# A change to a kernel

A Trainium2 kernel in Tile for eight cores. Each change is traced through the code before it is run; then its result is given, and at the end why.

## The inputs

From the reference program:

~~~python
kernel_name = 'mk_adj_preln_d4_adj_r2_ac5eaf'
~~~

The reference program's inputs, by name, type and shape, before any split over the cores:

~~~text
x: bfloat16 [128, 128, 128]
adj: bfloat16 [128, 128]
L0_gnn_Wg0: bfloat16 [128, 128]
L0_gnn_bg0: bfloat16 [128]
L0_gnn_Wg1: bfloat16 [128, 128]
L0_gnn_bg1: bfloat16 [128]
L0_gnn_Wih: bfloat16 [4, 512, 128]
L0_gnn_Whh: bfloat16 [4, 512, 128]
L0_gnn_bih: bfloat16 [4, 512]
L0_gnn_bhh: bfloat16 [4, 512]
L1_gnn_W1: bfloat16 [128, 128]
L1_gnn_b1: bfloat16 [128]
L1_gnn_W2: bfloat16 [128, 128]
L1_gnn_b2: bfloat16 [128]
L2_gnn_W1: bfloat16 [256, 128]
L2_gnn_b1: bfloat16 [256]
L2_gnn_g1: bfloat16 [256]
L2_gnn_be1: bfloat16 [256]
L2_gnn_W2: bfloat16 [128, 256]
L2_gnn_b2: bfloat16 [128]
L2_gnn_g2: bfloat16 [128]
L2_gnn_be2: bfloat16 [128]
L3_gnn_W1: bfloat16 [128, 256]
L3_gnn_W2: bfloat16 [256, 512]
L3_gnn_W3: bfloat16 [512, 128]
~~~

## The kernel

This version passes the check below. Parts that the changes do not touch are left out, as marked.

~~~python
import numpy as np
from concourse import mybir
F32=mybir.dt.float32; BF16=mybir.dt.bfloat16; I32=mybir.dt.int32
A=mybir.AluOpType; AF=mybir.ActivationFunctionType; AX=mybir.AxisListType
N=128
SC=4.0
F=64
J=16
LAG=2
SHAPES={"cols":([N,64],F32),"lam":([N,F],F32),"SG":([N,64],F32),"e":([N,N+1],F32),"IE":([N,2,N],F32),"BM":([N,2,N],F32),
    "PH":([N,16,2,18],F32),"ST":([N,2,8,2],F32),"Ncf":([N,F],F32),"Nc":([N,F+1],BF16),"iotab":([N,N],BF16),
    "Xn":([N,64],F32),"RS":([N,64],F32),"half":([N,8],F32),
    "lf_W0":([1,2,16],F32),"lf_W1":([1,2,16],F32),"lf_TH":([1,2,16],F32),"lf_FL":([1,1],F32)}
class Eig:
    def __init__(s, tc, pool, psum, adj):
        nc=s.nc=tc.nc; s.tc=tc; s.pool=pool; s.psum=psum
        s.held={}
        def T(n,sh=[N,N],d=F32):
            if n in s.held: return s.held[n]
            t=s.pool.tile(sh,d,name=n)
            return t
        s.T=T
        s.I=T("I"); s.shift=T("shift"); s.iota=T("iota"); s.pts=T("pts",[N,F])
        s.adjb=T("adjb",[N,N],BF16)
        nc.sync.dma_start(s.adjb[:],adj[:,:])
        pl=nc.gpsimd; v=nc.vector
        s.fz=T("fz",[N,512],BF16); v.memset(s.fz[:],0.0)
        rel=T("rel"); fl=dict(allow_small_or_imprecise_dtypes=True)
        pl.iota(rel[:],[[1,N]],base=0,channel_multiplier=-1,**fl)
        v.tensor_scalar(s.I[:],rel[:],0.0,None,A.is_equal)
        s.Ib=T("Ib",[N,N],BF16); v.tensor_scalar(s.Ib[:],rel[:],0.0,None,A.is_equal)
        pl.iota(s.pts[:],[[1,F]],base=0,channel_multiplier=F,**fl)
        pl.iota(s.iota[:],[[1,N]],base=0,channel_multiplier=0,**fl)
        s.pix=T("pix",[N,2]); pl.iota(s.pix[:],[[0,2]],base=0,channel_multiplier=1,**fl)
        v.tensor_scalar(s.shift[:],rel[:],1.0,None,A.is_equal)
    def filler(s,n):
        ft=s.P('fil')
        for a in n: s.mm(ft[:,0:a],s.Ib[:],s.fz[:,0:a])
    def hold(s,names):
        for n in names:
            sh,d=SHAPES.get(n,([N,N],F32)); s.held[n]=s.pool.tile(sh,d,name=n)
    def P(s,tag,n=N):
        return s.psum.tile([N,512],F32,name=tag,tag=tag)
    def mm(s,out,l,r,start=True,stop=True): s.nc.tensor.matmul(out,l,r,start=start,stop=stop)
    def bc(s,ap): return ap.broadcast_to([N,N])
    def setup(s):
        nc=s.nc; v=nc.vector; T=s.T
        s.a=T("a"); v.tensor_copy(s.a[:],s.adjb[:])
        s.filler([512]*9)
        pt=s.P("psA"); nc.tensor.transpose(pt[:,0:N],s.a[:],s.I[:])
        s.filler([512]*5)
        s.at=T("at"); v.tensor_copy(s.at[:],pt[:,0:N])
        c=s.c=T("cols",[N,64]); v.memset(c[:],0.0)
        v.reduce_sum(c[:,0:1],s.a[:],axis=AX.X); v.reduce_sum(c[:,1:2],s.at[:],axis=AX.X)
        jk=s.jk=T("jk")
        v.scalar_tensor_tensor(jk[:],s.a[:],1.0,s.I[:],A.mult,A.mult,accum_out=c[:,2:3])
        deg=c[:,3:4]
        v.tensor_tensor(deg,c[:,0:1],c[:,1:2],A.add); v.tensor_tensor(deg,deg,c[:,2:3],A.subtract)
        v.tensor_scalar(c[:,4:5],deg,1e-30,None,A.max)
        nc.scalar.activation(c[:,5:6],c[:,4:5],AF.Sqrt)
        v.reciprocal(c[:,6:7],c[:,5:6])
        v.tensor_tensor(c[:,9:10],c[:,6:7],c[:,6:7],A.mult); v.tensor_scalar(c[:,9:10],c[:,9:10],c[:,4:5],-0.5,A.mult,A.mult)
        v.scalar_tensor_tensor(c[:,6:7],c[:,9:10],1.5,c[:,6:7],A.add,A.mult)
        v.tensor_scalar(c[:,7:8],deg,0.0,None,A.is_gt)
        di=c[:,8:9]; v.tensor_tensor(di,c[:,6:7],c[:,7:8],A.mult)
        ps=s.P("psB"); s.mm(ps[:,0:N],s.bc(di),s.I[:])
        t=T("As");
        v.tensor_tensor(t[:],s.a[:],s.at[:],A.add)
        v.tensor_scalar(jk[:],s.I[:],deg,2.0,A.mult,A.mult)
        v.tensor_tensor(t[:],jk[:],t[:],A.subtract)
        v.tensor_scalar(t[:],t[:],di,0.5*SC,A.mult,A.mult)
        v.tensor_tensor(t[:],t[:],ps[:,0:N],A.mult)
        v.scalar_tensor_tensor(t[:],s.I[:],-SC,t[:],A.mult,A.add)
        s.As=t
        v.tensor_reduce(c[:,10:11],t[:],AX.X,A.add,apply_absolute_value=True)
        v.scalar_tensor_tensor(jk[:],t[:],1.0,s.I[:],A.mult,A.mult,accum_out=c[:,11:12])
        v.tensor_reduce(c[:,12:13],c[:,11:12],AX.X,A.add,apply_absolute_value=True)
        v.tensor_tensor(c[:,12:13],c[:,10:11],c[:,12:13],A.subtract)
        v.tensor_tensor(c[:,13:14],c[:,11:12],c[:,12:13],A.add)
        v.tensor_tensor(c[:,14:15],c[:,11:12],c[:,12:13],A.subtract)
        ps=s.P("psC"); s.mm(ps[:,0:N],s.bc(c[:,13:14]),s.I[:]); s.mm(ps[:,N:2*N],s.bc(c[:,14:15]),s.I[:])
        v.tensor_reduce(c[:,15:16],ps[:,0:N],AX.X,A.max)
        v.tensor_reduce(c[:,16:17],ps[:,N:2*N],AX.X,A.min)
        v.tensor_tensor(c[:,17:18],c[:,15:16],c[:,16:17],A.subtract)
        v.tensor_scalar(c[:,18:19],c[:,17:18],1.002/(N*F),None,A.mult)
        s.h=c[:,18:19]
        v.tensor_scalar(c[:,19:20],c[:,17:18],-0.001,None,A.mult)
        v.tensor_tensor(c[:,20:21],c[:,16:17],c[:,19:20],A.add); s.lo=c[:,20:21]
        s.lam=T("lam",[N,F]); v.tensor_scalar(s.lam[:],s.pts[:],s.h,s.lo,A.mult,A.add)
    def lanczos(s, steps=N, sturm=True, fill=None, burst=8, hook=None):
        nc=s.nc; v=nc.vector; T=s.T; tc=s.tc; ac=nc.scalar
        X=s.X=T("X"); R=s.R=T("R"); N2=s.N2=T("N2"); gam=s.gam=T("gam"); e2=s.e2=T("e2"); s.ne2=T("ne2")
        W2=128 if sturm else 1
        fill=((),(),(),(512,384),(256,)) if sturm else (((384,),(384,),(128,),(512,512,512)) if hook else ((256,),(256,),(256,),(512,384)))
        BT=T("BT"); sm=T("lsm",[N,16]); jk=T("ljk")
# ... lines 96 to 100 left out
        def filler(n):
            for a in n: s.mm(ft[:,0:a],Ib[:],fz[:,0:a])
# ... lines 103 to 110 left out
        def st_u(k):
            pk=p[k%3]
            if k%32==0 and k>0:
                pm=p[(k+2)%3]
                v.tensor_tensor(pm[:],pm[:],psc2[:],A.mult)
                v.tensor_tensor(pk[:],pk[:],psc2[:],A.mult)
            v.scalar_tensor_tensor(us[k%2][:],s.lam[:],gam[:,k:k+1],pk[:],A.subtract,A.mult)
            if k>0: ac.activation(v1[k%2][:],p[(k+2)%3][:],AF.Copy,scale=e2[:,k:k+1])
# ... lines 119 to 132 left out
        def st_c(k):
            ch=k//8; sg=sgn[ch%2]
            (v if ch==15 else nc.gpsimd).tensor_tensor(prod[:],sg[:,0:8*F],sg[:,F:9*F],A.mult)
        def st_m(k):
            ch=k//8
            for j in range(8): s.mm(cnt[:,0:F],Ib[:],prod[:,j*F:(j+1)*F],start=(ch==0 and j==0),stop=(ch==15 and j==7))
        STADD=v
        with tc.manual_schedule(engines={mybir.EngineType.PE,mybir.EngineType.DVE}):
          for k in range(steps):
            x=X[:,k:k+1]; r=R[:,k:k+1]; n2=N2[:,k:k+1]; resc=k%8==7; o=8*(k%2)
# ... lines 143 to 185 left out
    def neg(s,steps): s.nc.vector.tensor_scalar(s.ne2[:,0:steps],s.e2[:,0:steps],-1.0,None,A.mult)
    def counts(s):
        s.nc.vector.tensor_copy(s.T("Ncf",[N,F])[:],s.cntps[:,0:F])
    def bprep(s):
        nc=s.nc; v=nc.vector; T=s.T
        s.Nc=T("Nc",[N,F+1],BF16); v.tensor_copy(s.Nc[:,F:F+1],s.pix[:,0:1])
        s.iotab=T("iotab",[N,N],BF16); nc.gpsimd.tensor_copy(s.iotab[:],s.iota[:])
    def bins(s):
        nc=s.nc; v=nc.vector; T=s.T; c=s.c
# ... lines 195 to 199 left out
        H=T("bH",[N,N],BF16)
# ... lines 201 to 207 left out
    def vprep(s):
# ... lines 209 to 216 left out
        S=s.S=8; L=s.L=16
# ... lines 218 to 220 left out
    def vecs(s):
        nc=s.nc; v=nc.vector; T=s.T; c=s.c; S=s.S; L=s.L; PH=s.PH; ST=s.ST; e=s.e
        D=T("D"); v.tensor_scalar(D[:],s.gam[:],s.l0,-1.0,A.subtract,A.mult)
        C=T("C",[N,2,N])
# ... lines 225 to 232 left out
        M=T("vM",[N,2*S,2,2]); mx=T("vmx",[N,2*S]);
        v.tensor_reduce(mx[:],PH[:,:,:,L:L+2],AX.XY,A.max,apply_absolute_value=True)
        v.reciprocal(mx[:],mx[:])
        v.tensor_tensor(M[:],PH[:,:,:,L+1:L-1:-1],mx[:].unsqueeze(2).unsqueeze(3).broadcast_to([N,2*S,2,2]),A.mult)
# ... lines 237 to 247 left out
        R=T("vR",[N,2,N]); Rv=R[:].rearrange("p d (s l) -> p (d s) l",l=L)
# ... lines 249 to 273 left out
        QT=s.QT=T("QT"); v.tensor_copy(QT[:],xt[:,0:N])
# ... lines 275 to 278 left out
        ZT=T("ZT"); v.tensor_copy(ZT[:],pz[:,0:N])
# ... lines 280 to 282 left out
    def gaps(s,lam,it):
        nc=s.nc; v=nc.vector
        LR=s.LR=s.T("LR%d"%it); W=s.W=s.T("Wg%d"%it)
        pc=s.P("fil"); s.mm(pc[:,0:N],s.bc(lam),s.I[:])
        nc.scalar.copy(LR[:],pc[:,0:N])
        v.scalar_tensor_tensor(W[:],LR[:],lam,s.I[:],A.subtract,A.add)
        v.reciprocal(W[:],W[:])
        nc.gpsimd.tensor_tensor(W[:],W[:],s.I[:],A.subtract)
    def refine(s,it):
# ... lines 292 to 310 left out
        if it==0: s.gaps(c[:,38:39],1)
    def raw(s,pack):
        nc=s.nc; v=nc.vector; c=s.c; T=s.T
        qt=s.QT
        sel=T("sel",[N,4])
        for i,cc in enumerate((64,32,16)): nc.gpsimd.tensor_tensor(sel[:,i:i+1],s.I[:,cc-1:cc],s.I[:,cc:cc+1],A.add)
        nc.gpsimd.tensor_copy(sel[:,3:4],s.I[:,0:1])
        ps=s.P("psD"); s.mm(ps[:,0:4],qt[:],sel[:])
# ... lines 319 to 325 left out
        m=T("smk",[N,4])
        for i,cc in ((0,64),(1,32),(2,16)):
            v.tensor_scalar(w[:,4+i:5+i],sq[:,i:i+1],s.ne2[:,cc:cc+1],-1.0/1.136e-13,A.mult,A.mult)
        v.tensor_scalar(m[:,0:3],w[:,4:7],w[:,2:3],None,A.is_gt); v.memset(m[:,3:4],1.0)
        v.tensor_scalar(w[:,8:11],m[:,0:3],-1.0,1.0,A.mult,A.add)
# ... lines 331 to 338 left out
        v.tensor_scalar(sq[:,3:4],sq[:,3:4],-1.0,None,A.add)
        v.tensor_tensor(pack[:,N:N+4],sq[:],m[:],A.mult)
        v.tensor_copy(pack[:,0:N],s.UT[:])
class Tracker:
    def __init__(s,e):
        s.e=e; nc=s.nc=e.nc; v=nc.vector; T=e.T
        s.G=T("G"); s.Xn=T("Xn",[N,64]); s.RS=T("RS",[N,64]); s.trk=T("trk",[N,16*8]); s.half=T("half",[N,1])
        v.tensor_copy(s.G[:],e.I[:]); v.memset(e.SG[:],0.0); v.memset(s.half[:],0.5); v.memset(e.SG[:,0:1],1.0); v.memset(s.trk[:,0:1],-2e-6)
    def pe(s,k):
        k-=1
        if k<1: return
        s.pg=s.e.P("x5"); s.e.mm(s.pg[:,0:N-k],s.e.bc(s.Xn[:,k:k+1]),s.G[:,k:])
    def a(s,k):
# ... lines 352 to 357 left out
        G=s.G; q=s.Xn[:,k:k+1]; m=N-k; pg=s.pg; al=pg[:,0:1]
        t=s.trk[:,16*(k%8):16*(k%8)+16]; tl=s.trk[:,16*((k-1)%8):16*((k-1)%8)+1]
        v.tensor_scalar(t[:,1:2],al,tl,2.0,A.is_ge,A.mult)
        v.tensor_scalar(t[:,2:3],t[:,1:2],-1.0,None,A.add)
        v.tensor_scalar(e.SG[:,k:k+1],t[:,1:2],-1.0,1.0,A.mult,A.add)
        v.tensor_scalar(t[:,0:1],t[:,1:2],2e-6,-2e-6,A.mult,A.add)
        v.tensor_scalar(t[:,3:4],al,t[:,2:3],1.0,A.mult,A.add)
        v.scalar_tensor_tensor(t[:,5:6],G[:,k:k+1],t[:,2:3],q,A.mult,A.add)
    def b(s,k):
        e=s.e; v=s.nc.vector; k-=1
        if k<1: return
        G=s.G; m=N-k; t=s.trk[:,16*(k%8):16*(k%8)+16]; pg=s.pg
        v.reciprocal(t[:,4:5],t[:,3:4])
        v.tensor_scalar(t[:,6:7],t[:,5:6],t[:,4:5],-1.0,A.mult,A.mult)
        v.scalar_tensor_tensor(G[:,k+1:],pg[:,1:m],t[:,6:7],G[:,k+1:],A.mult,A.add)
class Leaf:
    n=16; ITERS=30
    fresh=True
    def __init__(s,e): s.e=e; s.nc=e.nc; s.T=e.T
    def again(s): s.fresh=True
    def prep(s):
        e=s.e; nc=s.nc; v=nc.vector; T=s.T; n=s.n
        d=s.d=T("lf_d",[N,n]); b=s.b=T("lf_b",[N,n]); c=s.c=T("lf_c",[N,16])
        s.ne=e.ne2
        nc.scalar.activation(b[:],e.ne2[:,1:n+1],AF.Sqrt,scale=-1.0)
        v.tensor_scalar(d[:],e.gam[:,0:n],SC,None,A.add)
        v.tensor_tensor(d[:,n-1:n],d[:,n-1:n],b[:,n-1:n],A.subtract)
        lam=T("lf_lam",[N,F]); v.tensor_scalar(lam[:],e.lam[:],SC,None,A.add)
        p=[T("lf_p%d"%i,[N,F]) for i in range(3)]; u=T("lf_u",[N,F])
        sg=T("lf_sg",[N,(n+1)*F],BF16)
        v.memset(p[2][:],0.0); v.memset(p[0][:],1.0); v.memset(sg[:,0:F],1.0)
        for k in range(n):
            pk=p[k%3]; pm=p[(k+2)%3]; pn=p[(k+1)%3]
            v.scalar_tensor_tensor(u[:],lam[:],d[:,k:k+1],pk[:],A.subtract,A.mult)
            v.scalar_tensor_tensor(pn[:],pm[:],s.ne[:,k:k+1],u[:],A.mult,A.add)
            nc.scalar.activation(sg[:,(k+1)*F:(k+2)*F],pn[:],AF.Sign)
        pr=T("lf_pr",[N,n*F],BF16)
        v.tensor_tensor(pr[:],sg[:,0:n*F],sg[:,F:(n+1)*F],A.mult)
        ct=T("lf_ct",[N,F]); v.tensor_reduce(ct[:],pr[:].rearrange("p (a f) -> p f a",f=F),AX.X,A.add)
        le=T("lf_le",[N,n]); tmp=T("lf_tmp",[N,F])
        for j in range(n):
            v.tensor_scalar(tmp[:],ct[:],float(2*j-n),0.0,A.is_le,A.add,accum_out=le[:,j:j+1])
        on=T("lf_on",[N,1]); v.memset(on[:],1.0)
        ps=e.P("psA"); s.e.mm(ps[0:n,0:1],le[:],on[:])
        th=s.th=T("lf_th",[n,1])
        v.tensor_scalar(th[:],ps[0:n,0:1],-0.5,e.h[0:n,:],A.add,A.mult)
        v.tensor_scalar(th[:],th[:],e.lo[0:n,:],SC,A.add,A.add)
        s.th0=T("lf_th0",[n,1]); v.tensor_copy(s.th0[:],th[:]); s.le=le
        for it in range(2): s.twist(it)
        z=s.z; I=e.I[0:n,0:n]
        s.W=[T("lf_W%d"%i,[1,2,n]) for i in range(2)]; s.TH=T("lf_TH",[1,2,n])
        ps=e.P("psB")
        e.mm(ps[0:1,0:n],z[:,n-1:n],I); e.mm(ps[0:1,n:2*n],z[:,0:1],I); e.mm(ps[0:1,2*n:3*n],th[:],I); e.mm(ps[0:1,3*n:4*n],th[:],I)
        v.tensor_copy(s.W[0][:].rearrange("p a b -> p (a b)"),ps[0:1,0:2*n]); v.tensor_copy(s.TH[:].rearrange("p a b -> p (a b)"),ps[0:1,2*n:4*n])
        s.FL=T("lf_FL",[1,1]); v.memset(s.FL[:],1.0)
    def twist(s,it):
        e=s.e; nc=s.nc; v=nc.vector; n=s.n
        if it==0:
            for nm in ("D","qf","qb","rf","rb","g","g2","zf","zb","z","aU","bD"): setattr(s,nm,s.T("lf_"+nm+"_",[n,n]))
            v.memset(s.aU[:,n-1:n],0.0); v.memset(s.bD[:,0:1],0.0)
        D,qf,qb,rf,rb,g,g2,zf,zb,z,aU,bD=(getattr(s,k)[:] for k in ("D","qf","qb","rf","rb","g","g2","zf","zb","z","aU","bD"))
# ... lines 419 to 427 left out
        v.tensor_scalar(g2,g,-1.0,None,A.mult); v.tensor_tensor(g2,g,g2,A.max)
        v.scalar_tensor_tensor(g2,e.iota[0:n,0:n],1e-9,g2,A.mult,A.add)
        v.tensor_reduce(c[:,0:1],g2,AX.X,A.min)
        v.tensor_scalar(g2,g2,c[:,0:1],None,A.is_equal)
        v.scalar_tensor_tensor(g,g,1.0,g2,A.mult,A.mult,accum_out=c[:,1:2])
# ... lines 433 to 437 left out
        v.scalar_tensor_tensor(g,z,1.0,z,A.mult,A.mult,accum_out=c[:,2:3])
# ... lines 439 to 443 left out
    def iterate(s,it,pool=False):
        nc=s.nc; v=nc.vector; n=s.n
        if s.fresh:
            s.fresh=False
            s.SQ=s.T("lf_SQ",[1,4,n]); s.S=s.T("lf_S",[1,64]); s.V=s.T("lf_V",[1,10,n])
        SQ=s.SQ; S=s.S; V=s.V; W=s.W[it%2]; Wo=s.W[(it+1)%2]; TH=s.TH; th=TH[:,0,:]
        o=32*(it%2); sc=lambda i,j=1: S[:,o+i:o+i+j]
        w=W[:,0,:]; vv=V[:,0,:]; a=sc(6); d1=sc(7)
        v.tensor_tensor(SQ[:,0:2,:],W[:],W[:],A.mult)
        v.tensor_reduce(sc(25),w,AX.X,A.max,apply_absolute_value=True)
        v.tensor_tensor(SQ[:,2:4,:],SQ[:,0:2,:],TH[:],A.mult)
        v.tensor_reduce(sc(20),SQ[:,0,:],AX.X,A.max)
        v.tensor_reduce(sc(0,4),SQ[:],AX.X,A.add)
        v.reciprocal(sc(4,2),sc(0,2))
        v.reciprocal(sc(26),sc(25))
        v.tensor_tensor(sc(6,2),sc(2,2),sc(4,2),A.mult)
        v.scalar_tensor_tensor(vv,th,a,w,A.subtract,A.mult)
        v.tensor_scalar(V[:,6,:],SQ[:,0,:],sc(20),None,A.is_lt)
        v.tensor_tensor(sc(24),d1,a,A.subtract)
        v.scalar_tensor_tensor(V[:,1,:],vv,1.0,vv,A.mult,A.mult,accum_out=sc(8))
        v.tensor_scalar(sc(8),sc(8),1e-36,None,A.max)
        v.scalar_tensor_tensor(V[:,2,:],V[:,1,:],1.0,th,A.mult,A.mult,accum_out=sc(9))
        v.reciprocal(sc(10),sc(8))
        v.scalar_tensor_tensor(V[:,8,:],V[:,1,:],sc(4),V[:,6,:],A.mult,A.mult,accum_out=sc(14))
        v.tensor_tensor(sc(11),sc(8),sc(4),A.mult)
        v.tensor_tensor(sc(12),sc(9),sc(10),A.mult)
        v.tensor_scalar(sc(16),sc(11),4.0,None,A.mult)
        v.tensor_tensor(sc(15),sc(12),a,A.subtract)
        v.scalar_tensor_tensor(sc(13),sc(12),float(np.float32(5.9604645e-8)**2),a,A.mult,A.mult)
        v.tensor_tensor(sc(18),sc(15),sc(15),A.mult)
        v.tensor_tensor(sc(14),sc(14),sc(13),A.is_le)
        if pool:
            nc.gpsimd.memset(sc(17),0.5)
            nc.gpsimd.tensor_tensor(sc(18),sc(18),sc(16),A.add); nc.gpsimd.tensor_tensor(sc(17),sc(18),sc(17),A.pow)
        else: nc.scalar.activation(sc(17),sc(18),AF.Sqrt,bias=sc(16))
        v.tensor_scalar(sc(19),sc(15),0.0,0.5,A.is_ge,A.subtract)
        v.scalar_tensor_tensor(sc(21),sc(15),-1.0,sc(15),A.mult,A.max)
        v.tensor_scalar(sc(22),sc(14),-1e8,1e8,A.mult,A.add)
        v.scalar_tensor_tensor(sc(19),sc(16),sc(22),sc(19),A.mult,A.mult)
        v.tensor_tensor(sc(21),sc(17),sc(21),A.add)
        v.tensor_scalar(V[:,2,:],th,a,sc(22),A.subtract,A.mult)
        v.tensor_scalar(V[:,8,:],vv,sc(14),1e8,A.mult,A.mult)
        v.reciprocal(sc(23),sc(21))
        v.scalar_tensor_tensor(V[:,8,:],w,sc(22),V[:,8,:],A.mult,A.add)
        v.tensor_scalar(V[:,6,:],V[:,6,:],sc(22),1.0,A.max,A.min)
        v.scalar_tensor_tensor(V[:,3,:],sc(19).broadcast_to([1,n]),sc(23),V[:,2,:],A.mult,A.add)
        v.tensor_scalar(sc(28),sc(14),1e-8,None,A.add)
        v.scalar_tensor_tensor(V[:,3,:],V[:,3,:],0.0,V[:,3,:],A.is_equal,A.add)
        v.scalar_tensor_tensor(V[:,8,:],V[:,8,:],sc(26),V[:,6,:],A.mult,A.mult)
        v.reciprocal(V[:,7,:],V[:,3,:])
        v.scalar_tensor_tensor(V[:,9,:],W[:,1,:],sc(28),V[:,6,:],A.mult,A.mult)
        v.tensor_tensor(Wo[:,0,:],V[:,7,:],V[:,8,:],A.mult)
        v.tensor_tensor(Wo[:,1,:],V[:,9,:],V[:,3,:],A.mult)
        v.tensor_tensor(sc(23),sc(19),sc(23),A.mult)
        v.scalar_tensor_tensor(sc(24),sc(24),sc(22),sc(23),A.mult,A.add)
        v.tensor_scalar(sc(24),sc(24),0.0,-2.0,A.is_gt,A.mult)
        v.scalar_tensor_tensor(s.FL[:],sc(24),1.0,s.FL[:],A.add,A.mult)
    def finish(s,pack):
        e=s.e; nc=s.nc
        on=s.T("lf_o1",[1,N]); nc.vector.memset(on[:],1.0)
        ps=e.P("psC"); e.mm(ps[:,0:1],on[:],s.FL[:])
        nc.vector.tensor_copy(pack[:,N+7:N+8],ps[:,0:1])
import concourse.bass as bass
from concourse.replica_groups import get_cc_xor_peer_info
from concourse.kernels.custom_comms.mesh import tile_mesh_alltoall_device
RG=[list(range(8))]
B=16
s_end=object(); ST1=1; ST3=2
class Net:
    def __init__(s, tc, pool, psum, ins, e):
        s.nc=tc.nc; s.tc=tc; s.pool=pool; s.psum=psum; s.ins=ins; s.e=e; s.i=0; s.evi=0
        s.tags=["n0","n1"]; s.evm=None; s.keep={}; s.pat="va"
    def T(s,n,sh,d=BF16):
        if n in s.keep: return s.keep[n]
        return s.pool.tile(sh,d,name=n)
    def hold(s,n,sh,d=BF16): s.keep[n]=s.pool.tile(sh,d,name=n)
    def np(s,d=F32):
        t=s.tags[s.i%len(s.tags)]; s.i+=1
        return s.psum.tile([N,512] if d==F32 else [N,1024],d,name=t,tag=t)
    def mm(s,out,l,r,start=True,stop=True): s.nc.tensor.matmul(out,l,r,start=start,stop=stop)
    def ev(s,out,in_,relu=False,bias=None,eng=None):
        nc=s.nc
        eng=eng or s.evm
        if eng is None:
            eng=s.pat[s.evi%len(s.pat)]; s.evi+=1
        if eng=="a":
            nc.scalar.activation(out,in_,AF.Relu if relu else AF.Identity,bias=bias if bias is not None else 0.0)
        elif relu:
            if bias is None: nc.vector.tensor_scalar(out,in_,0.0,None,A.max)
            else: nc.vector.tensor_scalar(out,in_,bias,0.0,A.add,A.max)
        elif bias is not None: nc.vector.tensor_scalar(out,in_,bias,None,A.add)
        else: nc.vector.tensor_copy(out,in_)
    def w(s,n,sh,src):
        t=s.T("w_"+n,sh); s.nc.sync.dma_start(t[:],src); return t
    def load0(s):
        nc=s.nc; ins=s.ins; T=s.T
        dq=nc.sync.dma_start
        s.xb=T("xb",[N,NL,N]); x=ins["x"].rearrange("b t d -> t b d")
        dq(s.xb[:,0:B,:],x[:,bass.ds(s.pid*B,B),:])
        for j in range(3): dq(s.xb[:,B+4*j:B+4*j+4,:],x[:,bass.ds((s.pid&3)*4+(80+16*j),4),:])
        w=s.w
        s.wih=w("wih",[N,16,N],ins["L0_gnn_Wih"].rearrange("p (g u) h -> u (p g) h",u=N))
# ... lines 546 to 553 left out
    def load1(s):
        ins=s.ins; T=s.T; w=s.w; dq=s.nc.sync.dma_start
        s.L1W1=w("l1w1",[N,N],ins["L1_gnn_W1"][:,:]); s.L1W2=w("l1w2",[N,N],ins["L1_gnn_W2"][:,:])
        s.vec=T("vec",[8,N])
        for j,nm in enumerate(("L1_gnn_b1","L2_gnn_g2","L2_gnn_be2")):
            dq(s.vec[j:j+1,:],ins[nm][None,:])
        dq(s.vec[3:5,:],ins["L2_gnn_g1"].rearrange("(a u) -> a u",u=N))
        dq(s.vec[5:7,:],ins["L2_gnn_be1"].rearrange("(a u) -> a u",u=N))
# ... lines 562 to 587 left out
    def prep1(s):
        nc=s.nc; v=nc.vector; T=s.T; e=s.e; Ib=e.Ib
        nc.gpsimd.memset(s.keep["ones1"][:],1.0); s.ones1=s.keep["ones1"]
        vf=T("vf",[8,N],F32); v.tensor_copy(vf[0:7,:],s.vec[0:7,:])
        ps=s.np(); nc.tensor.transpose(ps[:,0:7],vf[0:7,:],e.I[0:7,0:7])
        s.vc=T("vc",[N,8],F32); s.ev(s.vc[:,0:7],ps[:,0:7])
        s.w1T=T("w1T",[N,2,N]); s.w2T=T("w2T",[N,2,N])
        pt=s.np(BF16)
        for a in range(2):
            nc.tensor.transpose(pt[:,a*N:(a+1)*N],s.L2W1[:,a,:],Ib[:])
            nc.tensor.transpose(pt[:,(2+a)*N:(3+a)*N],s.L2W2[:,a*N:(a+1)*N],Ib[:])
        s.ev(s.w1T[:].rearrange("a b c -> a (b c)"),pt[:,0:256]); s.ev(s.w2T[:].rearrange("a b c -> a (b c)"),pt[:,256:512])
        c=e.c
        d=T("dg2",[N,4],F32)
        v.tensor_scalar(d[:,0:1],c[:,3:4],1.0,None,A.add)
        nc.scalar.activation(d[:,1:2],d[:,0:1],AF.Sqrt); v.reciprocal(d[:,2:3],d[:,1:2])
        ps=s.np(); s.mm(ps[:,0:N],d[:,2:3].broadcast_to([N,N]),e.I[:])
        ah=T("ahf",[N,N],F32); nc.gpsimd.tensor_tensor(ah[:],e.at[:],e.I[:],A.add)
        nc.gpsimd.tensor_scalar(ah[:],ah[:],d[:,2:3],0.0,A.mult,A.add)
        s.ahT=T("ahT",[N,N]); v.tensor_tensor(s.ahT[:],ah[:],ps[:,0:N],A.mult)
        s.wtT=T("wtT",[N,N]); nc.gpsimd.tensor_tensor(s.wtT[:],e.at[:],e.at[:],A.mult)
    def l0(s):
# ... lines 610 to 612 left out
        for g in range(NL//4):
            g1=T("g1_%d"%(g%2),[N,512]); s.agg(g1[:],h0,g,s.adjT[:])
            ps=s.np(); s.mm(ps[:],s.Wg0[:],g1[:],True,False)
            s.mm(ps[:],s.bg0[:],s.rs2[:].rearrange(f),False,True)
            h1=T("h1_%d"%(g%2),[N,512]); s.ev(h1[:],ps[:],relu=True)
            ps=s.np()
            s.mm(ps[:],s.on1[:],s.bg1[:].rearrange(f),True,False)
            for j in range(4): s.mm(ps[:,j*N:(j+1)*N],h1[:,j*N:(j+1)*N],s.Wg1[:],False,j==3)
            y2=T("y2_%d"%(g%2),[N,512]); s.ev(y2[:],ps[:])
            ps=s.np()
            for j in range(4): s.mm(ps[:,j*N:(j+1)*N],y2[:,j*N:(j+1)*N],s.adjT[:])
            s.ev(h2[:,4*g:4*g+4,:].rearrange(f),ps[:],relu=True)
        k=0
        for p in range(1,5):
            nw=N//p; sizes={1:[4]*7,2:[7]*4,3:[10,9,9],4:[14,14]}[p]
            G=[]; b0=0
            for nb in sizes: G.append(dict(b=b0,nb=nb,h=None,c=None)); b0+=nb
            for t in range(p):
                for S in G:
                    b0=S["b"]; nb=S["nb"]; n=nb*nw
                    x=h2[:,b0:b0+nb,t:t+p*(nw-1)+1:p]
                    gates={}
                    for gi,nm in ((0,"i"),(2,"g"),(1,"f"),(3,"o")):
                        if nm=="f" and t==0: continue
                        ps=s.np(); pv=ps[:,0:n].rearrange("p (a b) -> p a b",b=nw)
                        s.mm(pv,s.wihT[:,4*(p-1)+gi,:],x,True,t==0)
                        if t: s.mm(pv,s.whhT[:,4*(p-1)+gi,:],S["h"][:,0:n].rearrange("p (a b) -> p a b",b=nw),False,True)
                        o=T("lg_%s%d"%(nm,k%2),[N,512])
                        nc.scalar.activation(o[:,0:n],ps[:,0:n],AF.Tanh if nm=="g" else AF.Sigmoid,bias=s.bl[:,4*(p-1)+gi:4*(p-1)+gi+1])
                        gates[nm]=o
                    c=T("lc_%d"%(k%5),[N,512],F32)
                    v.tensor_tensor(c[:,0:n],gates["i"][:,0:n],gates["g"][:,0:n],A.mult)
# ... lines 645 to 662 left out
    def take4(s,main=False):
        nc=s.nc; v=nc.vector; T=s.T; pl=nc.gpsimd; ac=nc.scalar
        r3=s.rcv[:,0:4,:].rearrange("p a (b c) -> p (a b) c",c=N)
        sm=T("l1sm",[N,B],F32); sq=T("l1sq",[N,B],F32); jk=T("l1jk",[N,N])
        for b in range(B):
            ac.activation(s.x1[:,b,:],r3[:,b,:],AF.Copy,accum_out=sm[:,b:b+1])
            ac.activation(jk[:],r3[:,b,:],AF.Square,accum_out=sq[:,b:b+1])
        mv=T("l1mv",[N,3,B],F32)
        pl.tensor_scalar(mv[:,0,:],sm[:],1.0/N,0.0,A.mult,A.add)
        pl.tensor_tensor(mv[:,1,:],mv[:,0,:],mv[:,0,:],A.mult)
        pl.tensor_scalar(mv[:,2,:],sq[:],1.0/N,0.0,A.mult,A.add)
        pl.tensor_tensor(mv[:,1,:],mv[:,2,:],mv[:,1,:],A.subtract)
        pl.tensor_scalar(mv[:,1,:],mv[:,1,:],0.0,1e-5,A.max,A.add)
        r=T("l1r",[N,2,B],F32);
        if main: ac.activation(mv[:,2,:],mv[:,1,:],AF.Sqrt); v.reciprocal(r[:,0,:],mv[:,2,:])
        else: pl.memset(r[:,1,:],-0.5); pl.tensor_tensor(r[:,0,:],mv[:,1,:],r[:,1,:],A.pow)
        pl.tensor_tensor(r[:,1,:],mv[:,0,:],r[:,0,:],A.mult); pl.tensor_scalar(r[:,1,:],r[:,1,:],-1.0,0.0,A.mult,A.add)
        for b in range(B):
            ac.activation(s.h[:,b,:],r3[:,b,:],AF.Relu,bias=r[:,1,b:b+1],scale=r[:,0,b:b+1])
    def ln(s,src,nm,B=B,h=None):
        nc=s.nc; v=nc.vector; T=s.T
        st=T("st_"+nm,[N,B,6],F32); mv=T("mv_"+nm,[N,B,2],F32)
        for b in range(B):
            v.bn_stats(st[:,b,:],src[:,b,:]); v.bn_aggr(mv[:,b,:],st[:,b,:])
        r=T("r_"+nm,[N,B],F32); nb=T("nb_"+nm,[N,B],F32)
        eps=T("eps_"+nm,[N,1],F32); nc.gpsimd.memset(eps[:],1e-5)
        nc.scalar.activation(r[:],mv[:,:,1],AF.Sqrt,bias=eps[:])
        v.reciprocal(r[:],r[:])
        v.scalar_tensor_tensor(nb[:],mv[:,:,0],-1.0,r[:],A.mult,A.mult)
        h=h or s.h
        for b in range(B):
            if b%2==0 or s.evm: nc.scalar.activation(h[:,b,:],src[:,b,:],AF.Relu,bias=nb[:,b:b+1],scale=r[:,b:b+1])
            else:
                v.tensor_scalar(h[:,b,:],src[:,b,:],r[:,b:b+1],nb[:,b:b+1],A.mult,A.add)
                v.tensor_scalar(h[:,b,:],h[:,b,:],0.0,None,A.max)
        return h
    def warm(s,k,src):
        ft=s.psum.tile([N,512],F32,name="fil",tag="fil")
        for i in range(k): s.mm(ft[:],s.e.Ib[:],src)
    def lng(s,src,nm,g):
        nc=s.nc; v=nc.vector; T=s.T; q=slice(4*g,4*g+4)
        st=T("st_"+nm,[N,B,6],F32); mv=T("mv_"+nm,[N,B,2],F32)
        r=T("r_"+nm,[N,B],F32); nb=T("nb_"+nm,[N,B],F32)
        for b in range(4*g,4*g+4): v.bn_stats(st[:,b,:],src[:,b,:])
        for b in range(4*g,4*g+4): v.bn_aggr(mv[:,b,:],st[:,b,:])
        nc.scalar.activation(r[:,q],mv[:,q,1],AF.Sqrt,bias=s.eps[:])
        v.reciprocal(r[:,q],r[:,q])
        v.scalar_tensor_tensor(nb[:,q],mv[:,q,0],-1.0,r[:,q],A.mult,A.mult)
        for b in range(4*g,4*g+4):
            if b%2==0: nc.scalar.activation(s.h[:,b,:],src[:,b,:],AF.Relu,bias=nb[:,b:b+1],scale=r[:,b:b+1])
            else:
                v.tensor_scalar(s.h[:,b,:],src[:,b,:],r[:,b:b+1],nb[:,b:b+1],A.mult,A.add)
                v.tensor_scalar(s.h[:,b,:],s.h[:,b,:],0.0,None,A.max)
    def agg(s,out,h,g,rhs):
        ps=s.np()
        for j in range(4): s.mm(ps[:,j*N:(j+1)*N],h[:,4*g+j,:],rhs)
        s.ev(out,ps[:])
    def addT(s,dst,src,hT,B=B):
        nc=s.nc
        for g in range(B//4):
            pt=s.np(BF16)
            for j in range(4): nc.tensor.transpose(pt[:,j*N:(j+1)*N],hT[:,4*g+j,:],s.e.Ib[:])
            f="p a b -> p (a b)"
            nc.vector.tensor_tensor(dst[:,4*g:4*g+4,:].rearrange(f),pt[:,0:512],src[:,4*g:4*g+4,:].rearrange(f),A.add)
    def l1b(s,g):
        nc=s.nc; v=nc.vector; T=s.T; e=s.e; h=s.h
        Ub=s.Ub; UTb=s.UTb
        s.x2=s.x1; f="p a b -> p (a b)"
        ag=T("ag1_%d"%g,[N,512]); s.agg(ag[:],h,g,Ub[:])
        yield
        ps=s.np(); s.mm(ps[:],s.L1W1[:],ag[:])
        hm=T("hm1_%d"%g,[N,512]); s.ev(hm[:],ps[:],relu=True,bias=s.vc[:,0:1])
        yield
        s.warm(1,hm[:])
        ps=s.np(); s.mm(ps[:],s.ones1[:],s.b2r[:].rearrange(f),True,False)
        for j in range(4): s.mm(ps[:,j*N:(j+1)*N],hm[:,j*N:(j+1)*N],s.L1W2[:],False,j==3)
        o=T("o1_%d"%g,[N,512]); s.ev(o[:],ps[:])
        yield
        ps=s.np(); s.mm(ps[:],UTb[:],o[:])
        v.tensor_tensor(s.x2[:,4*g:4*g+4,:].rearrange(f),ps[:],s.x1[:,4*g:4*g+4,:].rearrange(f),A.add)
        yield
    @staticmethod
    def drive(gens,stagger):
        t=0; gens=list(gens); live=set(range(len(gens)))
        while live:
            for g in sorted(live):
                if t>=g*stagger and next(gens[g],s_end) is s_end: live.discard(g)
            t+=1
    def bnx(s,st,k,nm):
        nc=s.nc; v=nc.vector; T=s.T; tc=s.tc
        mine=T("bm_"+nm,[N,k,2],F32); every=T("be_"+nm,[N,8,k,2],F32)
        for a in range(k): v.bn_aggr(mine[:,a,:],st[:,a,:,:])
        with tc.collective(replica_groups=RG,shared_outs=[every[:]],sems=1) as cc:
            (rv,)=cc.sems
            cc.remote_dma_broadcast_einops(every[:],mine[:],remote_sem=rv,repeat="R p k f -> S p R k f")
            cc.wait_inc(rv,16,acquire=[every[:]])
        m=T("gm_"+nm,[N,k],F32); va=T("gv_"+nm,[N,k],F32); d=T("gd_"+nm,[N,8,k],F32)
        v.tensor_reduce(m[:],every[:,:,:,0].rearrange("p r k -> p k r"),AX.X,A.add)
        v.tensor_scalar(m[:],m[:],0.125,None,A.mult)
        for a in range(k): v.tensor_scalar(d[:,:,a],every[:,:,a,0],m[:,a:a+1],None,A.subtract)
        v.tensor_tensor(d[:],d[:],d[:],A.mult)
        v.tensor_tensor(d[:],d[:],every[:,:,:,1],A.add)
        v.tensor_reduce(va[:],d[:].rearrange("p r k -> p k r"),AX.X,A.add)
        eps=T("eps_"+nm,[N,1],F32); nc.gpsimd.memset(eps[:],1e-5)
        nc.scalar.activation(va[:],va[:],AF.Sqrt,bias=eps[:],scale=0.125)
        v.reciprocal(va[:],va[:])
        return m,va
    def l2(s):
        nc=s.nc; v=nc.vector; T=s.T; e=s.e; h=s.h
        s.eps=T("eps",[N,1],F32); nc.gpsimd.memset(s.eps[:],1e-5)
        xw=T("xw",[N,2,2048]); st=T("bst",[N,2,4,6],F32)
        def part(g):
            yield from s.l1b(g)
            s.lng(s.x2,"l2",g)
            yield
            ag=T("ag2_%d"%g,[N,512]); s.agg(ag[:],h,g,s.ahT[:])
            yield
            s.warm(1,ag[:])
            for a in range(2):
                ps=s.np(); s.mm(ps[:],s.w1T[:,a,:],ag[:])
                v.bn_stats(st[:,a,g,:],ps[:])
                nc.scalar.copy(xw[:,a,g*512:(g+1)*512],ps[:])
            yield
        s.pat="a"
        s.drive([part(g) for g in range(4)],ST1)
        s.warm(10,xw[:,1,1536:2048])
        m,r=s.bnx(st,2,"bn1")
        sc=T("bsc",[N,2],F32); sh=T("bsh",[N,2],F32)
        v.tensor_tensor(sc[:],s.vc[:,3:5],r[:],A.mult); v.tensor_tensor(sh[:],m[:],sc[:],A.mult); v.tensor_tensor(sh[:],s.vc[:,5:7],sh[:],A.subtract)
        hh=xw; o=T("o2",[N,B,N]); st2=T("bst2",[N,1,4,6],F32); f="p a b -> p (a b)"
        for g in range(4):
            sl=slice(g*512,(g+1)*512)
            nc.scalar.activation(hh[:,0,sl],xw[:,0,sl],AF.Relu,bias=sh[:,0:1],scale=sc[:,0:1])
            v.tensor_scalar(hh[:,1,sl],xw[:,1,sl],sc[:,1:2],sh[:,1:2],A.mult,A.add)
            v.tensor_scalar(hh[:,1,sl],hh[:,1,sl],0.0,None,A.max)
            ps=s.np(); s.mm(ps[:],s.w2T[:,0,:],hh[:,0,sl],True,False); s.mm(ps[:],s.w2T[:,1,:],hh[:,1,sl],False,True)
            s.warm(1,hh[:,1,sl])
            v.bn_stats(st2[:,0,g,:],ps[:]); nc.scalar.copy(o[:,4*g:4*g+4,:].rearrange(f),ps[:])
        s.warm(14,o[:,12:16,:].rearrange(f))
        m,r=s.bnx(st2,1,"bn2")
        sc=T("bsc2",[N,1],F32); sh=T("bsh2",[N,1],F32)
        v.tensor_tensor(sc[:],s.vc[:,1:2],r[:],A.mult)
        dg=T("dg",[N,N]); nc.scalar.activation(dg[:],e.I[:],AF.Copy,scale=sc[:])
        v.tensor_tensor(sh[:],m[:],sc[:],A.mult); v.tensor_tensor(sh[:],s.vc[:,2:3],sh[:],A.subtract)
        pr=s.np(); s.mm(pr[0:1,0:N],sh[:],e.I[:])
        row=T("shrow",[1,N]); nc.scalar.copy(row[:],pr[0:1,0:N])
        s.x3=s.x2
        def add(g):
            ps=s.np()
            for j in range(4):
                s.mm(ps[:,j*N:(j+1)*N],o[:,4*g+j,:],dg[:],j==0,False)
            s.mm(ps[:],s.ones1[:],row[:].unsqueeze(1).broadcast_to([1,4,N]),False,True)
            v.tensor_tensor(s.x3[:,4*g:4*g+4,:].rearrange(f),ps[:],s.x2[:,4*g:4*g+4,:].rearrange(f),A.add)
        s.add=add
    def l3(s,out):
        nc=s.nc; v=nc.vector; T=s.T; e=s.e; tc=s.tc; f="p a b -> p (a b)"; h=s.h
        every=[nc.dram_tensor("every%d"%g,[8,4,N,N],BF16) for g in range(4)]; mine=[T("mine%d"%g,[N,4,N]) for g in range(4)]
        with tc.collective(replica_groups=RG,shared_outs=[t[:] for t in every],sems=4) as cc:
            EP=mybir.EngineType
            def move(g):
                for arm in tc.SwitchCoreId([EP.Pool,EP.SP]):
                    r=arm.logical%8
                    if r:
                        if g<4:
                            to=get_cc_xor_peer_info(arm.logical,r,node_id_4=arm.node_id_4)
                            cc.remote_dma(every[g][r].rearrange("b n o -> n b o"),mine[g][:],remote_sem=cc.sems[g],
                                pid=to.peer_pid,routing_id=to.peer_routing_id,dma_engine_mask=to.peer_dma_mask)
                    else:
                        if g==0: cc.wait_entry_barrier(synchronizes=[])
                        if g<4: nc.sync.dma_start(out[4*g:4*g+4,:,:].rearrange("b n o -> n b o"),mine[g][:])
                        if g:
                            cnt=sum(bin(get_cc_xor_peer_info(arm.logical+q,q,node_id_4=arm.node_id_4).peer_dma_mask).count("1") for q in range(1,8))
                            cc.wait_inc(cc.sems[g-1],cnt,acquire=[every[g-1][:]])
                            nc.sync.dma_start(out.rearrange("(r b) n o -> r b n o",b=B)[1:8,4*g-4:4*g].rearrange("r b (p n) o -> r (b p) (n o)",n=4),
                                every[g-1][1:8].rearrange("r b (p n) o -> r (b p) (n o)",n=4))
            s.pat="aava"
            def part(g):
                s.add(g)
                yield
                s.lng(s.x3,"l3",g)
                yield
                ag=T("ag3_%d"%g,[N,512]); s.agg(ag[:],h,g,s.wtT[:])
                yield
                h1=T("h31_%d"%g,[N,4,2*N])
                for a in range(2):
                    ps=s.np()
                    for j in range(2): s.mm(ps[:,j*256:(j+1)*256],ag[:,(2*a+j)*N:(2*a+j+1)*N],s.L3W1[:])
                    s.ev(h1[:,2*a:2*a+2,:].rearrange(f),ps[:],relu=True)
                yield
                g2=T("g32_%d"%g,[N,2,512])
                for a in range(2):
                    ps=s.np()
                    for j in range(4): s.mm(ps[:,j*N:(j+1)*N],h1[:,j,a*N:(a+1)*N],s.wtT[:])
                    s.ev(g2[:,a,:],ps[:])
                yield
                h2=T("h32_%d"%g,[N,4,512])
                for q in range(4):
                    ps=s.np()
                    for a in range(2): s.mm(ps[:],s.L3W2[:,a,q*N:(q+1)*N],g2[:,a,:],a==0,a==1)
                    s.ev(h2[:,q,:],ps[:],relu=True)
                    if q==1: yield
                yield
                s3=T("s3_%d"%g,[N,4,N])
                ps=s.np()
                for j in range(4):
                    for q in range(4): s.mm(ps[:,j*N:(j+1)*N],h2[:,q,j*N:(j+1)*N],s.L3W3[:,q,:],q==0,q==3)
                s.ev(s3[:].rearrange(f),ps[:])
                yield
                ps=s.np(); s.mm(ps[:],s.wtT[:],s3[:].rearrange(f))
                v.tensor_tensor(mine[g][:].rearrange(f),ps[:],s.x3[:,4*g:4*g+4,:].rearrange(f),A.add)
                move(g)
                yield
            s.drive([part(g) for g in range(4)],ST3)
            move(4)
    def exchange(s,pack):
        nc=s.nc; v=nc.vector; tc=s.tc; T=s.T
        every=T("pk_all",[N,8,N+8])
        with tc.collective(replica_groups=RG,shared_outs=[every[:]],sems=1) as cc:
            (rv,)=cc.sems
            cc.remote_dma_broadcast_einops(every[:],pack[:],remote_sem=rv,repeat="R p f -> S p R f")
            cc.wait_inc(rv,16,acquire=[every[:]])
        t=T("sg4",[N,4],F32); sg=T("sg1",[N,1],F32)
        v.tensor_tensor(t[:],every[:,LEAF,N+4:N+8],every[:,TRK,N+4:N+8],A.add)
        v.scalar_tensor_tensor(t[:],every[:,MAIN,N:N+4],1.0,t[:],A.mult,A.mult,accum_out=sg[:])
        s.UTb=T("UTb",[N,N]); v.tensor_scalar(s.UTb[:],every[:,MAIN,0:N],sg[:],None,A.mult)
        pt=s.np(BF16); nc.tensor.transpose(pt[:,0:N],s.UTb[:],s.e.Ib[:])
        s.Ub=T("Ub",[N,N]); v.tensor_copy(s.Ub[:],pt[:,0:N])
LEAF=5; TRK=6; MAIN=7; NL=28
def input_shard_spec():
    return {}
def kernel(tc, ins, outs):
    nc=tc.nc
    pid=nc.partition_id()
    with tc.sbuf_pool(name="sb",bufs=1) as pool, tc.psum_pool(name="ps",bufs=1) as psum:
        e=Eig(tc,pool,psum,ins["adj"])
        n=Net(tc,pool,psum,ins,e); n.pid=pid
        n.load1()
        pack=pool.tile([N,N+8],BF16,name="pack"); nc.gpsimd.memset(pack[:],0.0)
        n.snd=pool.tile([N,8,512],BF16,name="snd"); n.rcv=pool.tile([N,8,512],BF16,name="rcv"); nc.gpsimd.memset(n.snd[:],0.0)
        n.on1=pool.tile([1,N],BF16,name="on1"); nc.gpsimd.memset(n.on1[:],1.0)
        n.hold("x1",[N,B,N],F32); n.hold("h_ln",[N,B,N]); n.hold("ones1",[1,N]); n.hold("vc",[N,8],F32)
        n.hold("w1T",[N,2,N]); n.hold("w2T",[N,2,N]); n.hold("ahT",[N,N]); n.hold("wtT",[N,N])
        n.x1=n.keep["x1"]; n.h=n.keep["h_ln"]
        e.hold(["a","at","cols","As","lam","SG","X","R","N2","gam","e2","ne2","e","IE","BM","PH","ST","Ncf","Nc","iotab",
            "lf_W0","lf_W1","lf_TH","lf_FL"])
        e.SG=e.T("SG"); lf=Leaf(e); post=["n0","n1","psA","psB","psC","psD","fil","x5"]
        CUT=27
        def arm(p): e.pool=n.pool=p
        with tc.sbuf_pool(name="sb2",bufs=1) as pool2:
            arm(pool2)
            with tc.If(pid!=MAIN) as c1:
                e.setup()
                with tc.If(pid<LEAF) as c2:
                    n.tags=post; n.evm=None
                    n.load0(); n.prep0(); n.l0(); n.ln(n.x1,"l1"); n.prep1()
                with c2.Else():
                    with tc.If(pid==LEAF) as c3:
                        e.lanczos(steps=17,sturm=False)
                        lf.prep()
                        for i in range(CUT): lf.iterate(i)
                    with c3.Else():
                        e.lanczos(steps=64,sturm=False,hook=Tracker(e))
            with c1.Else():
                e.setup(); e.lanczos(); e.counts(); e.bprep()
        tile_mesh_alltoall_device(tc,n.rcv[:],n.snd[:],replica_groups=RG)
        with tc.sbuf_pool(name="sb4",bufs=1) as pool4:
            arm(pool4)
            with tc.If(pid==MAIN) as c4:
                n.tags=["n0","n1"]; n.evm="a"
                e.bins(); e.vecs(); e.refine(0); e.refine(1); e.raw(pack)
                n.take4(True); n.prep1()
            with c4.Else():
                with tc.If(pid>=LEAF) as c5:
                    n.take4(); n.prep1()
                    with tc.If(pid==LEAF) as c6:
                        lf.again()
                        for i in range(CUT,lf.ITERS): lf.iterate(i,pool=True)
                        lf.finish(pack)
                    with c6.Else():
                        for i,cc in enumerate((64,32,16)): nc.vector.tensor_copy(pack[:,N+4+i:N+5+i],e.SG[:,cc-1:cc])
        with tc.sbuf_pool(name="sb3",bufs=1) as pool3:
            arm(pool3)
            n.evm=None; n.tags=post[:6]+post[7:]
            n.exchange(pack); n.l2(); n.l3(outs[0])
~~~

## The check

Each version is built for the chip and then run in the instruction-level simulator with its race detector on. The run must end, and the outputs must be finite and agree with the reference within bounds. A version can fail by a data race, a semaphore race, a deadlock, NaN or inf, wrong values, a read of memory that it has not written, or a refusal by the build. The simulator fills memory that was never written with NaN and refuses most reads of bytes that still belong to an earlier tile. Tile gives a tile its slot at its first write; tiles of one tag take their slots in the order in which the code first writes them, while other ready work may be reordered; a deadlock over slots is found when the kernel is built.

## Change 1, to the kernel above

~~~diff
--- before.py
+++ after.py
@@ -882,7 +882,7 @@
             cc.remote_dma_broadcast_einops(every[:],pack[:],remote_sem=rv,repeat="R p f -> S p R f")
             cc.wait_inc(rv,16,acquire=[every[:]])
         t=T("sg4",[N,4],F32); sg=T("sg1",[N,1],F32)
-        v.tensor_tensor(t[:],every[:,LEAF,N+4:N+8],every[:,TRK,N+4:N+8],A.add)
+        v.tensor_copy(t[:,0:3],every[:,TRK,N+4:N+7]); v.tensor_copy(t[:,3:4],every[:,LEAF,N+7:N+8])
         v.scalar_tensor_tensor(t[:],every[:,MAIN,N:N+4],1.0,t[:],A.mult,A.mult,accum_out=sg[:])
         s.UTb=T("UTb",[N,N]); v.tensor_scalar(s.UTb[:],every[:,MAIN,0:N],sg[:],None,A.mult)
         pt=s.np(BF16); nc.tensor.transpose(pt[:,0:N],s.UTb[:],s.e.Ib[:])
@@ -918,10 +918,11 @@
                 with c2.Else():
                     with tc.If(pid==LEAF) as c3:
                         e.lanczos(steps=17,sturm=False)
-                        lf.prep()
+                        lf.prep(); nc.gpsimd.memset(e.SG[:],0.0)
                         for i in range(CUT): lf.iterate(i)
                     with c3.Else():
                         e.lanczos(steps=64,sturm=False,hook=Tracker(e))
+                        for nm in ("lf_W0","lf_W1","lf_TH","lf_FL"): nc.gpsimd.memset(e.T(nm)[:],1.0)
             with c1.Else():
                 e.setup(); e.lanczos(); e.counts(); e.bprep()
         tile_mesh_alltoall_device(tc,n.rcv[:],n.snd[:],replica_groups=RG)
@@ -934,12 +935,10 @@
             with c4.Else():
                 with tc.If(pid>=LEAF) as c5:
                     n.take4(); n.prep1()
-                    with tc.If(pid==LEAF) as c6:
-                        lf.again()
-                        for i in range(CUT,lf.ITERS): lf.iterate(i,pool=True)
-                        lf.finish(pack)
-                    with c6.Else():
-                        for i,cc in enumerate((64,32,16)): nc.vector.tensor_copy(pack[:,N+4+i:N+5+i],e.SG[:,cc-1:cc])
+                    lf.again()
+                    for i in range(CUT,lf.ITERS): lf.iterate(i,pool=True)
+                    lf.finish(pack)
+                    for i,cc in enumerate((64,32,16)): nc.vector.tensor_copy(pack[:,N+4+i:N+5+i],e.SG[:,cc-1:cc])
         with tc.sbuf_pool(name="sb3",bufs=1) as pool3:
             arm(pool3)
             n.evm=None; n.tags=post[:6]+post[7:]
~~~

### Trace

1. The diff, hunk by hunk.
 - `exchange`: `t` [N,4] is filled by two copies, columns 0:3 from `every[:,TRK,N+4:N+7]` and column 3 from `every[:,LEAF,N+7:N+8]`. Before, it was the sum of both rows.
 - Core 5, after `lf.prep()`: a GpSimd memset of `e.SG` to 0.
 - Core 6, after `lanczos`: GpSimd memsets of `lf_W0`, `lf_W1`, `lf_TH`, `lf_FL` to 1.0.
 - Second phase: the `If(pid==LEAF)`/`Else` pair goes. Cores 5 and 6 both run `iterate` for 27, 28, 29, then `finish`, then three SG copies into `pack[:,N+4:N+7]`.

2. Exchange copies. Does each column of `t` still hold what it held? `pack` is zeroed at the start, so before the change core 5 sent zeros in N+4..N+6 and core 6 sent zero in N+7. The sum was therefore core 6's three signs and core 5's FL, and the copies select exactly these. Columns 0:3 and 3:4 cover all four, and the bf16 to fp32 copy on VectorE from SBUF is legal. Whatever core 6 now puts in N+7 and core 5 in N+4..N+6 is not read by these copies. This closes.

3. SG on core 5. Who writes the bytes read by `e.SG[:,cc-1:cc]`? `SG` is in `e.hold`, so it lies in the outer pool, shape [128,64]. The columns read are 63, 31 and 15, and the new memset covers all 64. `e.T("SG")` and `e.SG` are the same tile, so Tile orders the memset before the VectorE copy. On core 6, `Tracker.__init__` and `a` write SG as before. This closes.

4. State of `iterate` on core 6. `lf.W`, `lf.TH` and `lf.FL` are set in `lf.prep` through `T`, which returns the held tiles `lf_W0`, `lf_W1`, `lf_TH`, `lf_FL`. The memsets use `e.T(nm)`, so they reach the same tiles, with shapes [1,2,16] and [1,1]. GpSimd writes SBUF only. `lf.again()` makes the next `iterate` create `SQ`, `S`, `V` new in the pool `sb4`, once, because `fresh` is a Python flag and the arm is emitted once. No read of unwritten bytes arises from these names. The arithmetic on all-ones remains to be run.

5. Trip `it=27` on core 6: `W=s.W[1]`, `Wo=s.W[0]`, o=32, n=16.
 - SQ rows 0:2 are 1 and `sc(25)`=1. SQ rows 2:4 are 1·1=1 and `sc(20)`=1.
 - `sc(0,4)` = 16 each; `sc(4,2)` = 1/16; `sc(26)`=1; `sc(6,2)` = 16/16 = 1, so a=1 and d1=1.
 - `vv=(th-a)*w` = 0.
 - `V[:,6,:]` = (1 is_lt 1) = 0 for all sixteen elements, since each one equals the maximum.
 - `sc(24)`=0; V1=0; `sc(8)`=0, raised to 1e-36; `sc(9)`=0; `sc(10)`=1e36; `sc(14)`=0.
 - `sc(11)`=6.25e-38; `sc(12)`=0; `sc(16)`=2.5e-37; `sc(15)`=-1; `sc(13)`=0; `sc(18)`=1.
 - `sc(14)` = (0 is_le 0) = 1, so the converged branch is selected.
 - The pool path gives `sc(18)`=1 and `sc(17)`=1. All finite so far.

6. Second half of `it=27`.
 - `sc(22)` = 1·(-1e8)+1e8 = 0. `sc(19)` is -0.5, then (2.5e-37·0)·(-0.5), a zero. `sc(21)`=1, then 2; `sc(23)`=0.5.
 - V2=0; V8 = 0·1·1e8 = 0, then 1·0+0 = 0.
 - V6 = min(max(0,0),1) = 0.
 - V3 = 0·0.5+0 = 0, then (0==0)+0 = 1, so `V7` = 1. The zero guard holds here.
 - V8 = (0·1)·0 = 0. V9 = (1·1)·0 = 0.
 - `Wo[:,0,:]` = 1·0 = 0 and `Wo[:,1,:]` = 0·1 = 0.
 - `sc(23)`=0, `sc(24)`=0, is_gt gives 0, and FL = (0+1)·1 = 1.
 So this trip is finite, but it leaves `s.W[0]` at zero in both rows.

7. Trip `it=28`: `W=s.W[0]`, all zeros, o=0. Is anything between the squares and the reciprocals guarded? `SQ` = 0, `sc(25)`=0, `sc(0,4)` = 0. Then `v.reciprocal(sc(4,2),sc(0,2))` takes 1/0 and `v.reciprocal(sc(26),sc(25))` takes 1/0: both are inf. The next line, `v.tensor_tensor(sc(6,2),sc(2,2),sc(4,2),A.mult)`, is 0·inf = NaN. The only floors printed are 1e-36 on `sc(8)` and the is_equal patch on V3, and neither touches these scalars. `vv` is then NaN through `a`. The non-finite value is certain, and no schedule alters it.

8. Does it reach the outputs? `sc(24)` is NaN, and `v.tensor_scalar(sc(24),sc(24),0.0,-2.0,A.is_gt,A.mult)` compares NaN with 0, which gives 0 under ordinary comparison. FL therefore stays 1, and by step 2 core 6's column N+7 is not read by the copies. The result data probably stays finite. The inf and NaN are intermediates on core 6, though, written by VectorE on the way, and trip 29 would read `s.W[1]` derived from them.

9. Does core 5 meet the same? Its `W` and `TH` come from `prep` and 27 earlier trips, unchanged, and the three later trips are the same instructions as before. `twist` is partly left out, but the diff does not touch it. No new non-finite value follows there.

10. The removed If/Else. Which waits went with it? The branch edges inside `c5` only; Tile derives the order of `iterate`, `finish` and the copies from tile accesses. `finish` writes `pack[:,N+7:N+8]` from `psC` and the copies write N+4..N+6, so the columns are disjoint. `ps[:,0:1]` is one matmul with start and stop into a whole-bank tile, evacuated by VectorE. The Trainium skill lists collisions by bank and quadrant, and says Tile serializes two engines on one bank within a tensor; here the copy depends on the matmul anyway. This closes.

11. GpSimd in `iterate` on core 6: `memset`, add and pow on [1,1] SBUF scalars, no PSUM operand. Legal. Space in `sb4`: the arms shared one pool already, with the same names, so nothing new is allocated.

12. Weighing. The exchange, the SG bytes, the tile names, the PSUM use and the removed branches all close. What remains is core 6's dummy run: equal weights make every element the maximum, so the first trip deflates all sixteen to zero and the second trip divides by zero. It is certain on every schedule. The forecast is a failure by inf and then NaN on the way; the remaining doubt is that these values do not flow into the outputs.

Verdict before the run: it produces NaN or inf (chance of passing: 19 in 100).

### Result

The version produced NaN or inf.

~~~text
concourse.bass_interp.WorkerFailure: Worker process crashed during simulation: 7 (exit code 1)
Worker 7 raised bass_rust.NonfiniteError: lf_S_9911 has 2 nonfinite elements, 100%
~~~

## Trying a fix

Step 7 found it: `v.reciprocal(sc(4,2),sc(0,2))` writes exactly 2 elements of `lf_S`, both inf, hence 100%. Worker 7 printed it; only `iterate`'s cores make `lf_S`. Core 6 needs distinct poles and a unique largest weight; seeding these leaves core 5's arithmetic untouched.

~~~diff
--- before.py
+++ after.py
@@ -924,4 +924,6 @@
                         e.lanczos(steps=64,sturm=False,hook=Tracker(e))
                         for nm in ("lf_W0","lf_W1","lf_TH","lf_FL"): nc.gpsimd.memset(e.T(nm)[:],1.0)
+                        nc.gpsimd.memset(e.T("lf_W1")[:,0,0:1],2.0)
+                        for i in range(2): nc.gpsimd.tensor_copy(e.T("lf_TH")[:,i,:],e.iota[0:1,0:16])
             with c1.Else():
                 e.setup(); e.lanczos(); e.counts(); e.bprep()
~~~

Trip 27 starts with weights 2,1,...,1 and poles 0..15: a is about 6.3, `sc(14)` is 0, and the shifted poles are about th-1.75, none zero. Trips 28 and 29 keep a unique maximum at pole 2, unconverged, with nonzero sums. Everything stays finite. No tile is added, and `e.iota` is in the outer pool. The remaining risk is a later fault in the merged arm that the early stop hid. Chance of passing: 89 in 100.

The patched version passed the check.

The pass confirms that core 6's three dummy trips stay finite, so the patch cures the fault and gives up no part of the change. It does not confirm the forecast's "unique maximum at pole 2"; the patched version was not run on a chip. Only `lf_W1` gets the larger weight, which suits the odd first trip: with an even `CUT`, `lf_W0` would be read first, still all ones, and would need it instead.

## Why change 1 failed

The rule, from code and message: a non-finite intermediate can stop the simulator even if no output uses it, and `iterate` needs a nonzero weight in each row of `W` in every trip. Equal weights leave no element below the maximum, so one trip deflates them all to zero. In the passing kernel only core 5 ran these lines, on weights made by `lf.prep()`.

On a chip only the checker objects: core 6's FL goes to its `pack[:,N+7:N+8]`, while `exchange` takes that column from `LEAF`.

The trace in hindsight. The forecast was right. Step 7 decided it, on the arithmetic of steps 5 and 6, and the pass of the patched version, which changes only the placeholder values, bears it out. Step 10 credits the Trainium skill with two things: its PSUM page gives the collisions by bank and quadrant, while the serializing is Tile's own behaviour, and the copy waits on the matmul anyway. The result settles the doubt of step 12, that the values "do not flow into the outputs": here a non-finite intermediate was enough to fail. Step 8's NaN compare, "gives 0 under ordinary comparison", is a guess that no run shows, since the first run stopped earlier. Step 9 touches the partly left-out `twist`; its conclusion that core 5 stays finite agrees with the pass.

To carry over. When a core is made to run an iteration on placeholder data just to drop a branch, run the placeholder by hand past the first trip: equal values can meet a maximum mask and a convergence test that zero the state before an unguarded reciprocal.
